# A change to a kernel

A Trainium2 kernel in raw Bass. Each change is traced through the code before it is run; then its result is given, and at the end why.

## The inputs

From the reference program:

~~~python
kernel_name = 'mk_xattn_ffn_d2_seqx_r8_c9b1b0'
~~~

The reference program's inputs, by name, type and shape:

~~~text
x: float32 [4, 512, 128]
ctx_768: float32 [4, 77, 96]
L0_xattn_Wq: float32 [128, 128]
L0_xattn_bq: float32 [128]
L0_xattn_Wk: float32 [96, 128]
L0_xattn_bk: float32 [128]
L0_xattn_Wv: float32 [96, 128]
L0_xattn_bv: float32 [128]
L0_xattn_Wo: float32 [128, 128]
L0_xattn_bo: float32 [128]
L0_ffn_Ws1: float32 [128, 64]
L0_ffn_Ws2: float32 [64, 128]
L0_ffn_W1: float32 [8, 128, 64]
L0_ffn_W2: float32 [8, 64, 128]
L0_ffn_Wr: float32 [128, 8]
L1_xattn_Wq: float32 [128, 128]
L1_xattn_bq: float32 [128]
L1_xattn_Wk: float32 [96, 128]
L1_xattn_bk: float32 [128]
L1_xattn_Wv: float32 [96, 128]
L1_xattn_bv: float32 [128]
L1_ffn_Ws: float32 [128, 8]
L1_ffn_bs: float32 [8]
L1_ffn_W1: float32 [8, 128, 512]
L1_ffn_b1: float32 [8, 512]
L1_ffn_W2: float32 [8, 512, 128]
L1_ffn_b2: float32 [8, 128]
~~~

## The kernel

This version passes the check below. Parts that the changes do not touch are left out, as marked.

~~~python
from contextlib import ExitStack
import numpy as np
import concourse.bass as bass
from concourse import mybir
F32 = mybir.dt.float32
BF16 = mybir.dt.bfloat16
F16 = mybir.dt.float16
I32 = mybir.dt.int32
U16 = mybir.dt.uint16
ALU = mybir.AluOpType
ACT = mybir.ActivationFunctionType
X = mybir.AxisListType.X
P = 128
B, T, D = 4, 512, 128
J = T // P
NT = B * J
NK, DC = 77, 96
H = 16
HD = D // H
HK = H * NK
G = 4
GH = H // G
GK = GH * NK
GC = -(-GK // P)
CW = -(-GK // GC)
CH = G * GC
WINDOW = max(c * CW % NK for c in range(GC)) + CW
GD = GH * HD
E, F = 8, 512
FC = F // P
CAP = B * T // E
SH = CAP // P
F0 = 64
EPS = 1e-5
CLAMP = 1e4
PART_MAX = 256.0
ROW = D + E
BITS = 30
HEAD_GROUPS = ((0, 6), (6, 6), (12, 4))
FAST, SLOTS = 2, CH
SKIP = 2
FIRST = float(np.array([((1 << FAST * SKIP) - 1) << (BITS - FAST * SKIP)], np.int32).view(np.float32)[0])
def chunk_rows(c):
    return min(CW, GK - c * CW)
def constants():
    r = np.arange(P)
    ident = np.eye(P, dtype=np.float32)
    head_mask = (r[:, None] // HD == np.arange(H)[None]).astype(np.float32)
    part_mask = (r[:, None] % GD // HD == np.arange(GH)[None]).astype(np.float32)
    rows = np.arange(GC)[None, :, None] * CW + r[:, None, None]
    own_head = (rows // NK == np.arange(GD)[None, None] // HD) & (r[:, None, None] < CW) & (rows < GK)
    value_mask = own_head.astype(np.float32).reshape(P, GC * GD)
    slot = np.stack([r + P * s for s in range(SH)], 1).astype(np.float32)
    c32 = np.concatenate([ident, head_mask, value_mask, slot], 1)
    prefix = (r[:, None] <= r[None]).astype(np.float32)
    same = r[:, None] // NT == r[None] // NT
    before = (same & (r[:, None] % NT < r[None] % NT)).astype(np.float32)
    ones = np.ones((P, P), np.float32)
    same = same.astype(np.float32)
    slots = np.broadcast_to(np.arange(CAP, dtype=np.float32), (P, CAP))
    neg = -1.0 * (np.arange(HK)[None] // NK == np.arange(H)[:, None]).astype(np.float32)
    c16 = np.ascontiguousarray(np.concatenate([ident, prefix, before, ones, same, slots], 1).view(np.uint16)[:, 1::2])
# ... lines 63 to 71 left out
def program(nc, a, out):
    NSTEP = BITS // FAST
    K = 1 << FAST
    with ExitStack() as ctx:
        def sb(name, shape, dt=F32):
            return ctx.enter_context(nc.sbuf_tensor(name, shape, dt))
        def sem(name):
            return ctx.enter_context(nc.semaphore(name))
        gather_rows = nc.dram_tensor("gather_rows", (B * T, ROW), F32).ap()
        psum = ctx.enter_context(nc.psum_tensor("psum", [P, 8, 512], F32))
        bank = [psum[:, i, :] for i in range(8)]
        NV = GC * GD
        c32 = sb("c32", [P, P + H + NV + SH + E + GH])
        ident = c32[:, 0:P]
        head_mask = c32[:, P:P + H]
        value_mask = c32[:, P + H:P + H + NV].rearrange("p (c d) -> p c d", c=GC)
        slot_no = c32[:, P + H + NV:P + H + NV + SH]
        own = c32[:, P + H + NV + SH:P + H + NV + SH + E]
        part_mask = c32[:, P + H + NV + SH + E:]
        c16 = sb("c16", [P, 5 * P + CAP], BF16)
        neg_head = sb("neg_head", [P, HK], BF16)
        ident16, prefix, before, ones16, same16 = (c16[:, i * P:(i + 1) * P] for i in range(5))
        slots16 = c16[:, 5 * P:5 * P + CAP]
        tile_rows = sb("tile_rows", [P, E], F16)
# ... lines 96 to 157 left out
        passing = sb("passing", [P, K, P], BF16)
        survivors = sb("survivors", [P, K, K])
        count16 = sb("count16", [P, K], BF16)
        pre = sb("pre", [P, P], BF16)
        base = sb("base", [P, 3])
        past = sb("past", [P, CAP], BF16)
        onehot = sb("onehot", [P, CAP], BF16)
        cum = sb("cum", [P, P], BF16)
        cumx = sb("cumx", [P, E, P], BF16)
        le = sb("le", [P, SH, E // 2, P], BF16)
        pcount = sb("pcount", [P, SH, E])
        idx = sb("idx", [P, SH, E], I32)
        xin = pT[:, 0, 0:5, :].rearrange("p a t -> p (a t)")[:, 0:E * SH * ROW].rearrange("p (e s n) -> p e s n", e=E, s=SH)
        xinT = sb("xinT", [P, 2, CAP])
        suspect = sb("suspect", [P, 6])
        scratch = xnT[:, 0, 0:E * NT]
        suspect16 = sb("suspect16", [P, 1], BF16)
        flag = sb("flag", [1, 1], I32)
        hg = pT[:, 1, 0:4, :].rearrange("p a t -> p (a t)").rearrange("p (u c n) -> p u c n", u=2, c=FC)
        y = pT[:, 1, 4:8, :].rearrange("p a t -> p (a t)").rearrange("p (e s n) -> p e s n", e=E, s=SH)
        S_ps, ST_ps = bank[0:2], bank[2:4]
        tail2_ps, tail1_ps, prep_ps = bank[4], bank[5:7], bank[7]
        def logits(ps):
            return ps[:, 0:J * E].rearrange("p (j e) -> p j e", j=J)
        v_ps = prep_ps[0:CW, 0:GC * D]
        mT_ps = prep_ps[0:H, 0:256].bitcast(BF16)
        O_ps, den_ps = tail1_ps
        k4_ps, q4_ps = psum[:, 0:G, 0:B * NK], psum[:, G:2 * G, :]
        ld_x = [sem(f"ld_x{b}") for b in range(B)]
        ld_ctx, ld_c32, ld_c16, ld_kv, ld_q, ld_bo = (sem(n) for n in ("ld_ctx", "ld_c32", "ld_c16", "ld_kv", "ld_q", "ld_bo"))
        ld_neg, ld_k, ld_q0, ld_bq = sem("ld_neg"), sem("ld_k"), sem("ld_q0"), sem("ld_bq")
        ld_ffn, ld_rt, ld_rc, ld_b1, ld_b2 = (sem(n) for n in ("ld_ffn", "ld_rt", "ld_rc", "ld_b1", "ld_b2"))
        ld_w = [sem(f"ld_w{e}") for e in range(E)]
        out_base, out_add = sem("out_base"), sem("out_add")
        rows_out = [sem(f"rows_out{b}") for b in range(B)]
        got = [sem(f"got{e}") for e in range(E)]
        ones_set, ctxT_ps_done, ctxT_done = sem("ones_set"), sem("ctxT_ps_done"), sem("ctxT_done")
        kT_ps_done, kT_done, w_k4_done, w_q4_done = (sem(n) for n in ("kT_ps_done", "kT_done", "w_k4_done", "w_q4_done"))
        k4_ps_done, k_hi_done, k_lo_done, k_stack_done = (sem(n) for n in ("k4_ps_done", "k_hi_done", "k_lo_done", "k_stack_done"))
        q4_ps_done, q4_hi_done, q4_lo_done, b_q4_done = (sem(n) for n in ("q4_ps_done", "q4_hi_done", "q4_lo_done", "b_q4_done"))
        q_hi_done, q_lo_done = sem("q_hi_done"), sem("q_lo_done")
        q_stack_done = [sem(f"q_stack_done{b}") for b in range(B)]
        v_ps_done, v8_done = sem("v_ps_done"), sem("v8_done")
# ... lines 201 to 218 left out
        probT_ps_done, part_ps_done, chosenT_done = sem("probT_ps_done"), sem("part_ps_done"), sem("chosenT_done")
        chosen_done, chosenT_ps_done, pre_done, base_ps_done, cumx_done, idx_ps_done, idx_done = (
            sem(n) for n in ("chosen_done", "chosenT_ps_done", "pre_done", "base_ps_done", "cumx_done", "idx_ps_done", "idx_done"))
        xinT_ps_done, xinT_done, h_ps_done, gelu_done, y_ps_done, y_done = (
            sem(n) for n in ("xinT_ps_done", "xinT_done", "h_ps_done", "gelu_done", "y_ps_done", "y_done"))
        half_set, zeroed = sem("half_set"), sem("zeroed")
        suspect_done, flag_ps_done, flag_done, turn = sem("suspect_done"), sem("flag_ps_done"), sem("flag_done"), sem("turn")
        eq_done, rank_ps_done, ld_g = sem("eq_done"), sem("rank_ps_done"), sem("ld_g")
        dve_chain, pool_chain = sem("dve_chain"), sem("pool_chain")
        UNITS = B + 1
        halves = ((0, J // 2, (bank[2], bank[3]), bank[5]), (J // 2, J, (bank[0], bank[1]), bank[7]))
        def units(t):
            return [(t, 0, J, tail1_ps, tail2_ps)] if t < B - 1 else [(t + k, *half) for k, half in enumerate(halves)]
        def layer1_slot(t, s):
            if t == B - 2 and s >= 7:
                return s + 3
            return s if t < B - 1 else s - 2
        def router1_slot(t, s):
            return s + 3 if t == B - 2 else s
        def last_unit(t):
            return t + len(units(t))
        def tokens(dram, b):
            return dram[b].rearrange("(p j) d -> p j d", j=J)
        PREFIX = (("fetch", 4), ("rstd0", 2), ("norm0", 1), ("turn0", 1), ("turned0", 1), ("query", 1), ("queried", 1), ("score", 3))
        NAN = PREFIX + (("nan", 6),)
        TILE = PREFIX + (
# ... lines 245 to 254 left out
        LOADS = 32
        NAN_N, TILE_N = sum(n for _, n in NAN), sum(n for _, n in TILE)
        AFTER_NAN = LOADS + NT * NAN_N
        FLAGGED = 5
        TURNS_ALL = AFTER_NAN + FLAGGED + NT * TILE_N
        class Turns:
            def __init__(self, eng, stages, name, at):
                self.eng, self.at, self.k = eng, at + sum(n for _, n in stages[:[m for m, _ in stages].index(name)]), 0
            def __call__(self, held=True):
                self.eng.wait_ge(turn, self.at + self.k)
                if not held and self.eng is nc.vector:
                    self.eng.memset(idle[:, 0:1], 0.0)
                if not held and self.eng is nc.gpsimd:
                    self.eng.tensor_tensor(idle[:, 1:2], half_neg[:, 0:1], half_neg[:, 0:1], ALU.add)
                self.k += 1
            def end(self, ins):
                ins.then_inc(turn, 1)
# ... lines 272 to 287 left out
        def start_general(eng):
            if eng is nc.vector:
                eng.wait_ge(out_add, 16 * SH * E)
                eng.memset(spans["w"][:, HK:], 0.0).then_inc(half_set, 1)
                eng.memset(finite, 1.0).then_inc(half_set, 1)
                eng.wait_ge(half_set, 3)
            if eng is nc.sync:
                eng.wait_ge(y_done, E)
                eng.wait_ge(out_add, 16 * SH * E)
                eng.dma_start(g_w1.rearrange("p (e f) -> p e f", e=E), a["L0_ffn_W1"].rearrange("e d f -> d e f")).then_inc(turn, 16)
                eng.dma_start(g_w2, a["L0_ffn_W2"].rearrange("e f d -> f e d")).then_inc(ld_g, 16)
                eng.wait_ge(ld_g, 16)
                eng.wait_ge(turn, 16)
                for _ in range(16):
                    eng.sem_inc(turn, 1)
        def prefix_stages(eng, stages, at, i):
            if eng is nc.vector:
                go = Turns(eng, stages, "fetch", at)
                go(); go.end(eng.tensor_copy(spans["x"], x[:, bass.ds(i, 1), :].rearrange("p o d -> p (o d)")))
                go(); go.end(eng.tensor_tensor(kbd, kT[:, bass.ds(i // J, 1), :].broadcast_to([P, H, NK]),
                                               head_mask.unsqueeze(2).broadcast_to([P, H, NK]), ALU.mult))
                layer_stats(eng, go)
# ... lines 310 to 312 left out
                go(); go.end(eng.tensor_scalar(spans["q"], bank[1][:, 0:P], b_q[:, 0:1], None, ALU.add))
            if eng is nc.gpsimd:
                layer_rstd(eng, Turns(eng, stages, "rstd0", at))
            if eng is nc.tensor:
# ... lines 317 to 327 left out
        def layer_stats(eng, go):
            go(); go.end(eng.bn_stats(spans["stats"], spans["x"]))
            go(held=False); go.end(eng.bn_aggr(spans["mv"], spans["stats"]))
        def layer_rstd(eng, go):
            go(held=False); go.end(eng.tensor_scalar(spans["ve"], spans["mv"][:, 1:2], EPS, None, ALU.add))
            go(); go.end(eng.tensor_tensor(spans["rstd"], spans["ve"], half_neg[:, 0:1], ALU.pow))
        def normalised(eng, go, to):
            go(); go.end(eng.tensor_scalar(to, spans["x"], spans["mv"][:, 0:1], spans["rstd"], ALU.subtract, ALU.mult))
        def find_nan(eng, i):
            at = LOADS + i * NAN_N
            prefix_stages(eng, NAN, at, i)
            if eng is nc.vector:
                go = Turns(eng, NAN, "nan", at)
                w = spans["w"][:, 0:HK]
                for g, (h0, n) in enumerate(HEAD_GROUPS):
                    go(); go.end(eng.tensor_copy(w[:, h0 * NK:(h0 + n) * NK], bank[2 + g][:, 0:n * NK]))
                go(); go.end(eng.tensor_tensor(w, w, w, ALU.is_equal))
                go(); go.end(eng.tensor_reduce(spans["one"][:, 0:1], w, X, ALU.min))
                go(); go.end(eng.tensor_tensor(finite, finite, spans["one"][:, 0:1], ALU.min))
        def count_nan(eng):
            if eng is nc.vector:
                eng.wait_ge(turn, AFTER_NAN)
                eng.tensor_scalar(suspect16[:], finite, -1.0, 1.0, ALU.mult, ALU.add).then_inc(turn, 1)
                eng.wait_ge(turn, AFTER_NAN + 2)
                eng.tensor_scalar(nan_seen, bank[0][:, 0:1], 0.5, None, ALU.is_gt).then_inc(turn, 1)
                eng.wait_ge(turn, AFTER_NAN + 3)
                eng.tensor_scalar(keep, nan_seen, -1.0, 1.0, ALU.mult, ALU.add).then_inc(turn, 1)
                eng.wait_ge(turn, AFTER_NAN + 4)
                eng.tensor_scalar(uniform, nan_seen, 1.0 / NK, None, ALU.mult).then_inc(turn, 1)
            if eng is nc.tensor:
                eng.wait_ge(turn, AFTER_NAN + 1)
                eng.matmul(bank[0][:, 0:1], ones16, suspect16[:], start=True, stop=True).then_inc(turn, 1)
        def run_tile(eng, i):
            at = AFTER_NAN + FLAGGED + i * TILE_N
            prefix_stages(eng, TILE, at, i)
            def stage(name):
                return Turns(eng, TILE, name, at)
            if eng is nc.vector:
# ... lines 366 to 379 left out
                go(); go.end(eng.tensor_copy(spans["k1"][:, 0:NK], k1T[:, bass.ds(i // J, 1), :].rearrange("p o k -> p (o k)")))
                go(); go.end(eng.tensor_copy(spans["v1"][0:NK, :], v1[:, bass.ds(i // J, 1), :].rearrange("p o k -> p (o k)")))
                go(); go.end(eng.tensor_tensor(spans["x"], spans["x"], bo_rows[:], ALU.add))
                go = stage("add_att")
# ... lines 384 to 387 left out
                go(); go.end(eng.tensor_copy(spans["lg"], bank[1][:, 0:E]))
                go(held=False); go.end(eng.max(spans["top"], spans["lg"]))
                go(); go.end(eng.tensor_tensor(spans["a"][:, 0:1], spans["top"][:, 1:2], spans["top"][:, 0:1], ALU.subtract))
                go = stage("route_weights")
# ... lines 392 to 427 left out
                go(); go.end(eng.tensor_scalar(spans["b"], spans["row"][:, D:ROW], 0.0, None, ALU.max))
                go(); go.end(eng.tensor_tensor(prob[:, :, bass.ds(i, 1)], spans["a"].unsqueeze(2), spans["b"].unsqueeze(2), ALU.add))
            if eng is nc.gpsimd:
                for n in (1, 2, 3):
                    layer_rstd(eng, stage(f"rstd{n}"))
# ... lines 433 to 445 left out
                def turned(name, b, src, rows=P):
                    go = stage(name)
                    go(); go.end(eng.transpose(bank[b][0:rows, 0:P], src, ident))
                def product(name, to, lhsT, rhs):
                    go = stage(name)
                    go(); go.end(eng.matmul(to, lhsT, rhs, start=True, stop=True))
# ... lines 452 to 466 left out
                def one(name, to, src, func=ACT.Copy, **more):
                    go = stage(name)
                    go(); go.end(eng.activation(to, src, func, **more))
# ... lines 470 to 485 left out
            if eng is nc.sync:
                go = stage("store")
                go()
                eng.dma_start(out.rearrange("b (p j) d -> p b j d", j=J)[:, bass.ds(i // J, 1), bass.ds(i % J, 1), :],
                              spans["x"].rearrange("p (a b d) -> p a b d", a=1, b=1)).then_inc(turn, 16)
                eng.dma_start(gather_rows.rearrange("(b p j) n -> p b j n", b=B, j=J)[:, bass.ds(i // J, 1), bass.ds(i % J, 1), :],
                              spans["row"].rearrange("p (a b d) -> p a b d", a=1, b=1)).then_inc(turn, 16)
        block = ctx.enter_context(nc.Block())
        @block.sync
        def _(sp):
            sp.dma_start(x[:, 0:J, :], tokens(a["x"], 0)).then_inc(ld_x[0], 16)
            sp.dma_start(w_q[:, 0, :], a["L0_xattn_Wq"]).then_inc(ld_q0, 16)
            sp.dma_start(x[:, J:2 * J, :], tokens(a["x"], 1)).then_inc(ld_x[1], 16)
            sp.dma_start(c16[:].bitcast(U16), a["c_bf16"]).then_inc(ld_c16, 16)
            sp.wait_ge(zeroed, 1)
            sp.dma_start(neg_head[0:H, :].bitcast(U16), a["c_neg"]).then_inc(ld_neg, 16)
            for b in range(2, B):
                sp.dma_start(x[:, b * J:(b + 1) * J, :], tokens(a["x"], b)).then_inc(ld_x[b], 16)
            for n, w in ((1, "L1_xattn_Wq"), (2, "L0_xattn_Wo")):
                sp.dma_start(w_q[:, n, :], a[w]).then_inc(ld_q, 16)
            sp.dma_start(b_q[:, 1:2], a["L1_xattn_bq"].rearrange("(d o) -> d o", o=1)).then_inc(ld_q, 16)
            sp.dma_start(bo_rows[:], a["L0_xattn_bo"].rearrange("(o d) -> o d", o=1).broadcast_to([P, D])).then_inc(ld_bo, 16)
            sp.dma_start(w_s1[:], a["L0_ffn_Ws1"]).then_inc(ld_ffn, 16)
            sp.dma_start(w_s2[:], a["L0_ffn_Ws2"]).then_inc(ld_ffn, 16)
            sp.dma_start(w_r[:, 0, :], a["L0_ffn_Wr"]).then_inc(ld_rt, 16)
            sp.dma_start(w_r[:, 1, :], a["L1_ffn_Ws"]).then_inc(ld_rt, 16)
            sp.dma_start(bs_rows[:], a["L1_ffn_bs"].rearrange("(o d) -> o d", o=1).broadcast_to([P, E])).then_inc(ld_rt, 16)
            sp.dma_start(tile_rows[:], a["c_rows"]).then_inc(ld_rc, 16)
            sp.dma_start(bit_steps[:], a["c_bits"]).then_inc(ld_rc, 16)
            sp.dma_start(b1_rows[:], a["L1_ffn_b1"].rearrange("e (c p) -> (e c) p", p=P)).then_inc(ld_b1, 16)
            sp.dma_start(b2_rows[:], a["L1_ffn_b2"].rearrange("(o e) d -> o e d", o=1).broadcast_to([P, E, D])).then_inc(ld_b2, 16)
            def stack_queries(b):
                for r, (part, split) in enumerate(((q_hi, q_hi_done), (q_hi, q_hi_done), (q_lo, q_lo_done), (q_lo, q_lo_done))):
                    if r % 2 == 0:
                        sp.wait_ge(split, b)
                    for g in range(G):
                        sp.dma_start(q_stack[r * GD:(r + 1) * GD, b, g, :],
                                     part[g * GD:(g + 1) * GD, b % 2, :]).then_inc(q_stack_done[b], 16)
            stack_queries(1)
            for ph in range(B + 3):
                if ph + 2 < B:
                    stack_queries(ph + 2)
                if ph == B - 1:
                    for e in range(E):
                        sp.dma_start(w1[:, e, :], a["L1_ffn_W1"][e]).then_inc(ld_w[e], 16)
                        sp.dma_start(w2[:, e, :, :], a["L1_ffn_W2"][e].rearrange("(c p) d -> p c d", p=P)).then_inc(ld_w[e], 16)
                b = ph - 3
                if 0 <= b:
                    sp.wait_ge(prob_done, last_unit(b))
                    sp.dma_start(gather_rows[b * T:(b + 1) * T, :].rearrange("(p j) n -> p j n", j=J),
                                 xrow[:, b % 2, :, :]).then_inc(rows_out[b], 16)
                b = ph - 2
                if 0 <= b < B:
                    sp.wait_ge(res3_done, last_unit(b))
                    sp.dma_start(tokens(out, b), res[:, b * J:(b + 1) * J, :]).then_inc(out_base, 16)
            sp.wait_ge(out_base, 16 * B)
            sp.wait_ge(flag_done, 1)
            with sp.If(sp.value_load(flag[0:1, 0:1], min_val=0, max_val=1) > 0):
                start_general(sp)
                with sp.Fori(0, NT) as i:
                    run_tile(sp, i)
                sp.wait_ge(turn, TURNS_ALL)
        @block.scalar
        def _(act):
            act.dma_start(ctx_in[:], a["ctx_768"].rearrange("b k c -> k b c")).then_inc(ld_ctx, 16)
            act.dma_start(c32[:], a["c_f32"]).then_inc(ld_c32, 16)
            act.dma_start(w_kv[0:DC, 0, :], a["L0_xattn_Wk"]).then_inc(ld_k, 16)
            act.dma_start(w_kv[DC:DC + 1, 0, :], a["L0_xattn_bk"].rearrange("(o d) -> o d", o=1)).then_inc(ld_k, 16)
            act.dma_start(b_q[:, 0:1], a["L0_xattn_bq"].rearrange("(d o) -> d o", o=1)).then_inc(ld_bq, 16)
            def copy_T(n, u, ps, j0=0, j1=J):
                cols = slice(j0 * P, j1 * P)
                act.wait_ge(xnT_ps_done[n], u + 1)
                nc.scalar.copy(xnT[:, n, cols], ps[:, cols]).then_inc(xnT_done[n], 1)
            act.wait_ge(ctxT_ps_done, 1)
            act.wait_ge(ones_set, 1)
            for o in range(0, WINDOW, NK):
                n = min(NK, WINDOW - o)
                ins = nc.scalar.copy(ctxT[0:DC, :, o:o + n],
                                     tail1_ps[1][0:DC, 0:B * NK].rearrange("p (b k) -> p b k", b=B)[:, :, 0:n])
            ins.then_inc(ctxT_done, 1)
            copy_T(0, 0, prep_ps)
            for u in range(2):
                act.wait_ge(k4_ps_done, u + 1)
                nc.scalar.activation(k_parts[:, 2 * u:2 * u + 2].rearrange("p g b k -> p g (b k)"), k4_ps[:, 2 * u:2 * u + 2, :], ACT.Copy,
# ... lines 570 to 576 left out
            def q_high(b):
                act.wait_ge(q_ps_done, b)
                if b >= 3:
                    act.wait_ge(q_stack_done[b - 2], 256)
                nc.scalar.activation(q_hi[:, b % 2, :], prep_ps[:, :], ACT.Identity, bias=b_q[:, 0:1]).then_inc(q_hi_done, 1)
            copy_T(0, 1, prep_ps)
            q_high(1)
            for ph in range(B + 3):
                b = ph
                for s in range(SLOTS):
# ... lines 587 to 634 left out
                    for u, j0, j1, _, ps in units(t) if 0 <= t < B else ():
                        if s == router1_slot(t, 0):
                            copy_T(3, u, ps, j0, j1)
                        if s == router1_slot(t, 1):
                            act.wait_ge(sub2_done, u + 1)
                            nc.scalar.activation(lg[:, t % 2, j0:j1], lg[:, t % 2, j0:j1], ACT.Exp).then_inc(exp2_done, 1)
            def experts(again):
                for e in range(E):
                    n = again * E + e
                    act.wait_ge(xinT_ps_done, n + 1)
                    nc.scalar.copy(xinT[:, e % 2, :], bank[e % 2][:, 0:CAP]).then_inc(xinT_done, 1)
                    if n >= 2:
                        act.wait_ge(y_ps_done, n - 1)
                    for c in range(FC):
                        act.wait_ge(h_ps_done, n * FC + c + 1)
                        nc.scalar.activation(hg[:, e % 2, c, :], bank[2 + c][:, 0:CAP], ACT.Gelu_apprx_tanh,
                                             bias=b1[:, e * FC + c:e * FC + c + 1]).then_inc(gelu_done, 1)
            act.wait_ge(b1_done, 1)
            experts(0)
            act.wait_ge(flag_done, 1)
            with act.If(act.value_load(flag[0:1, 0:1], min_val=0, max_val=1) > 0):
                with act.Fori(0, NT) as i:
                    find_nan(act, i)
                with act.Fori(0, NT) as i:
                    run_tile(act, i)
                experts(1)
        @block.tensor
        def _(pe):
            def transposes(n, b, ps, j0=0, j1=J):
                src = xrow[:, b % 2, :, 0:D] if n == 3 else xn[:, n]
                for j in range(j0, j1):
                    ins = pe.transpose(ps[:, j * P:(j + 1) * P], src[:, j, :], ident)
                ins.then_inc(xnT_ps_done[n], 1)
            def prep_T(b):
                pe.wait_ge(xn_done[0], b + 1)
                if b == 1:
                    pe.wait_ge(q4_lo_done, 2)
                if b >= 2:
                    pe.wait_ge(mT_done, b - 1)
                if b >= 3:
                    pe.wait_ge(v8_done, b - 2)
                transposes(0, b, prep_ps)
            def prep_q(b):
                pe.wait_ge(xnT_done[0], b + 1)
                pe.matmul(prep_ps[:, :], w_q[:, 0, :], xnT[:, 0, :], start=True, stop=True).then_inc(q_ps_done, 1)
# ... lines 680 to 701 left out
            def values(b):
                for c in range(GC):
                    o = c * CW % NK
                    ins = pe.matmul(v_ps[:, c * D:(c + 1) * D], ctxT[:, b, o:o + CW], w_kv[:, 1, :], start=True, stop=True)
                ins.then_inc(v_ps_done, 1)
            def scores_T(b, s):
# ... lines 708 to 713 left out
                pe.matmul(ST_ps[s % 2][0:n, :], k_stack[:, b, g].rearrange("p h k -> p (h k)")[:, o:o + n], q_stack[:, b, g, :],
                          start=True, stop=False)
                pe.matmul(ST_ps[s % 2][0:n, :], neg_head[:, g * GK + o:g * GK + o + n], mT[:, b % 2, :], start=False,
                          stop=True).then_inc(st_ps_done, 1)
# ... lines 718 to 762 left out
            for ph in range(B + 3):
                b = ph
                for s in range(SLOTS):
# ... lines 766 to 862 left out
                    for u, j0, j1, _, ps in units(t) if 0 <= t < B else ():
# ... lines 864 to 866 left out
                        if s == router1_slot(t, 1):
# ... lines 868 to 870 left out
                            ins.then_inc(lg1_ps_done, 1)
            def threshold(again):
                pe.transpose(bank[7][:, 0:P], prob[:].rearrange("p e t -> p (e t)"), ident).then_inc(probT_ps_done, 1)
                for i in range(0 if again else SKIP, NSTEP):
                    pe.wait_ge(ge_done, i - SKIP + 1 + again * NSTEP)
                    pe.matmul(bank[6][:, 0:K], same16, count16[:], start=True, stop=True).then_inc(cnt_ps_done, 1)
            def indices(again):
                pe.wait_ge(pre_done, again + 1)
                pe.matmul(bank[6][:, 0:1], before, pre[:, P - 1:P], start=True, stop=True)
                pe.matmul(bank[6][:, 1:2], same16, pre[:, P - 1:P], start=True, stop=True).then_inc(base_ps_done, 1)
                for g in range(2):
                    pe.wait_ge(cumx_done, 2 * again + g + 1)
                    for h in range(SH):
                        oh = onehot[:, h * P:(h + 1) * P]
                        if g == 0:
                            pe.matmul(bank[4 + h][:, 0:E], oh, tile_rows[:], start=True, stop=True)
                        pe.matmul(bank[2 * h + g][:, :], oh, cumx[:, 4 * g:4 * g + 4, :].rearrange("p e t -> p (e t)"), start=True,
                                  stop=True).then_inc(idx_ps_done, 1)
            def rows_T(again, e):
                n = again * E + e
                pe.wait_ge(got[e], 16 * SH * (again + 1))
                if e >= 2:
                    pe.wait_ge(xinT_done, n - 1)
                else:
                    pe.wait_ge(idx_done, 2 * again + 2)
                for h in range(SH):
                    ins = pe.transpose(bank[e % 2][:, h * P:(h + 1) * P], xin[:, e, h, 0:D], ident)
                ins.then_inc(xinT_ps_done, 1)
            def experts(again):
                rows_T(again, 0)
                for e in range(E):
                    n = again * E + e
                    pe.wait_ge(xinT_done, n + 1)
                    pe.wait_ge(ld_w[e], 32)
                    for c in range(FC):
                        if n >= 1:
                            pe.wait_ge(gelu_done, (n - 1) * FC + c + 1)
                        pe.matmul(bank[2 + c][:, 0:CAP], w1[:, e, c * P:(c + 1) * P], xinT[:, e % 2, :], start=True,
                                  stop=True).then_inc(h_ps_done, 1)
                    if e + 1 < E:
                        rows_T(again, e + 1)
                    if n >= 2:
                        pe.wait_ge(y_done, n - 1)
                    for h in range(SH):
                        for c in range(FC):
                            if h == 0:
                                pe.wait_ge(gelu_done, n * FC + c + 1)
                            ins = pe.matmul(bank[6 + e % 2][:, h * P:(h + 1) * P], hg[:, e % 2, c, h * P:(h + 1) * P], w2[:, e, c, :],
                                            start=(c == 0), stop=(c == FC - 1))
                    ins.then_inc(y_ps_done, 1)
            pe.wait_ge(prob_done, UNITS)
            threshold(0)
            indices(0)
            experts(0)
            pe.wait_ge(suspect_done, 1)
            pe.matmul(bank[0][0:1, 0:1], ones16[:, 0:1], suspect16[:], start=True, stop=True).then_inc(flag_ps_done, 1)
            pe.wait_ge(flag_done, 1)
            with pe.If(pe.value_load(flag[0:1, 0:1], min_val=0, max_val=1) > 0):
                with pe.Fori(0, NT) as i:
                    find_nan(pe, i)
                count_nan(pe)
                with pe.Fori(0, NT) as i:
                    run_tile(pe, i)
                pe.wait_ge(turn, TURNS_ALL)
                threshold(1)
                pe.wait_ge(chosenT_done, 1)
                pe.transpose(bank[6][:, 0:P // 2].bitcast(BF16), chosenT[:], ident16)
                pe.transpose(bank[7][:, 0:P // 2].bitcast(BF16), passing[:, 0, :], ident16).then_inc(part_ps_done, 1)
                pe.wait_ge(eq_done, 1)
                pe.matmul(bank[6][:, 0:E * B], prefix, eqb[:], start=True, stop=True)
                pe.matmul(bank[7][:, 0:E * B], ones16, eqb[:], start=True, stop=True)
                pe.matmul(bank[7][:, E * B:E * B + E], ones16, gtb[:], start=True, stop=True).then_inc(rank_ps_done, 1)
                pe.wait_ge(chosen_done, 1)
                pe.transpose(bank[6][:, 0:P // 2].bitcast(BF16), chosen[:].rearrange("p e t -> p (e t)"), ident16).then_inc(chosenT_ps_done, 1)
                indices(1)
                experts(1)
        @block.vector
        def _(dve):
            count = [0]
            def settle(ins):
                count[0] += 1
                ins.then_inc(dve_chain, 1)
                dve.wait_ge(dve_chain, count[0])
            def ln_stats(n, src, j0=0, j1=J):
                for j in range(j0, j1):
                    ins = dve.bn_stats(stats[:, n, j, :], src[:, j, :])
                settle(ins)
                for j in range(j0, j1):
                    ins = dve.bn_aggr(mv[:, n, j, :], stats[:, n, j, :])
                ins.then_inc(var_done[n], 1)
            def ln_apply(n, u, src, dst, j0=0, j1=J):
                dve.wait_ge(rstd_done[n], u + 1)
                for j in range(j0, j1):
                    ins = dve.tensor_scalar(dst[:, j, :], src[:, j, :], mv[:, n, j, 0:1], rstd[:, n, j:j + 1],
                                            ALU.subtract, ALU.mult)
                ins.then_inc(xn_done[n], 1)
            def rtiles(b):
                return res[:, b * J:(b + 1) * J, :]
# ... lines 969 to 978 left out
            def ln3_apply(t):
                if t >= 2:
                    dve.wait_ge(rows_out[t - 2], 16)
                for u, j0, j1, _, _ in units(t):
                    ln_apply(3, u, rtiles(t), xrow[:, t % 2, :, 0:D], j0, j1)
            def ln0_stats(b):
                dve.wait_ge(ld_x[b], 16)
                ln_stats(0, x[:, b * J:(b + 1) * J, :])
            def ln0_apply(b):
                src = x[:, b * J:(b + 1) * J, :]
                if b >= 1:
                    dve.wait_ge(xnT_ps_done[0], b)
                ln_apply(0, b, src, xn[:, 0])
            def q_low(b):
                dve.wait_ge(q_hi_done, b)
                if b >= 3:
                    dve.wait_ge(q_stack_done[b - 2], 256)
                dve.scalar_tensor_tensor(q_lo[:, b % 2, :], prep_ps[:, :], b_q[:, 0:1], q_hi[:, b % 2, :], ALU.add,
                                         ALU.subtract).then_inc(q_lo_done, 1)
            def maxima(b, j, groups=range(G)):
                for g in groups:
                    u = (b * J + j) * G + g
                    dve.wait_ge(s_ps_done, u + 1)
                    dve.tensor_reduce(mrow[:, b % 2, j, g * GH:(g + 1) * GH], S_ps[u % 2][:, 0:GK].rearrange("p (h k) -> p h k", h=GH),
                                      X, ALU.max).then_inc(max_done, 1)
            def maxima_out(b):
                dve.wait_ge(mT_ps_done, b + 1)
                dve.tensor_copy(mT[0:H, b % 2, :], mT_ps).then_inc(mT_done, 1)
                dve.tensor_reduce(reach[:, b:b + 1], mrow[:, b % 2].rearrange("p j h -> p (j h)"), X, ALU.max,
                                  apply_absolute_value=True)
            def values_out(b):
                dve.wait_ge(v_ps_done, b + 1)
                for c in range(GC):
                    ins = dve.tensor_tensor(v8[0:CW, b, c], v_ps[:, c * D:(c + 1) * D].rearrange("p (g d) -> p g d", g=G),
                                            value_mask[0:CW, c, :].unsqueeze(1).broadcast_to([CW, G, GD]), ALU.mult)
                ins.then_inc(v8_done, 1)
            def normalise(b):
                dve.wait_ge(o_ps_done, b + 1)
                for _, j0, j1, _, _ in units(b):
                    cols = slice(j0 * P, j1 * P)
                    settle(dve.reciprocal(rden[:, cols], den_ps[:, cols]))
                    dve.tensor_tensor(attT[:, cols], O_ps[:, cols], rden[:, cols], ALU.mult).then_inc(attT_done, 1)
            with nc.allow_low_precision("a shift of the exponent that numerator and denominator share"):
# ... lines 1022 to 1061 left out
                for ph in range(B + 3):
                    b = ph
                    for s in range(SLOTS):
# ... lines 1065 to 1138 left out
                        if 0 <= t < B and t != B - 2 and s == 10:
                            ln3_apply(t)
                def threshold(again):
                    bits = bit_steps[:].rearrange("p (i k) -> p i k", k=K)
                    dve.memset(count16[:], float(CAP))
                    settle(dve.memset(follow[:], 0.0 if again else FIRST))
                    first = 0 if again else SKIP
                    dve.tensor_tensor(cand[:].bitcast(I32), follow[:, 0, :].bitcast(I32), bits[:, first, :], ALU.bitwise_or)
                    dve.wait_ge(probT_ps_done, again + 1)
                    settle(dve.tensor_copy(probT[:], bank[7][:, 0:P]))
                    for i in range(first, NSTEP):
                        for k in range(1, K):
                            ins = dve.tensor_scalar(passing[:, k, :], probT[:], cand[:, k:k + 1], None, ALU.is_ge, ALU.add,
                                                    accum_out=count16[:, k:k + 1])
                        ins.then_inc(ge_done, 1)
                        settle(dve.tensor_tensor(follow[:].bitcast(I32), cand[:].bitcast(I32).unsqueeze(2).broadcast_to([P, K, K]),
                                                 bits[:, i + 1, :].unsqueeze(1).broadcast_to([P, K, K]), ALU.bitwise_or))
                        dve.wait_ge(cnt_ps_done, i - SKIP + 1 + again * NSTEP)
                        settle(dve.scalar_tensor_tensor(survivors[:], bank[6][:, 0:K].unsqueeze(2).broadcast_to([P, K, K]), CAP - 0.5,
                                                        follow[:], ALU.is_ge, ALU.mult))
                        settle(dve.tensor_reduce(cand[:], survivors[:].rearrange("p j k -> p k j"), X, ALU.max))
                def indices(again):
                    dve.tensor_tensor_scan(pre[:], ones16, chosenT[:], 0.0, ALU.mult, ALU.add).then_inc(pre_done, 1)
                    dve.wait_ge(base_ps_done, again + 1)
                    settle(dve.tensor_copy(base[:, 0:1], bank[6][:, 0:1]))
                    dve.tensor_scalar(base[:, 2:3], bank[6][:, 1:2], float(CAP), None, ALU.is_equal)
                    settle(dve.tensor_tensor(base[:, 1:2], pre[:, P - 1:P], base[:, 0:1], ALU.add))
                    dve.tensor_scalar(cum[:], pre[:], base[:, 0:1], None, ALU.add)
                    settle(dve.tensor_scalar(past[:], slots16, base[:, 1:2], None, ALU.is_ge))
                    dve.scalar_tensor_tensor(onehot[:], slots16, base[:, 0:1], past[:], ALU.is_ge, ALU.subtract)
                    for e in range(E):
                        ins = dve.tensor_scalar(cumx[:, e, :], cum[:], own[:, e:e + 1], None, ALU.mult)
                        if e % 4 == 3:
                            ins.then_inc(cumx_done, 1)
                    for g in range(2):
                        es = slice(4 * g, 4 * g + 4)
                        for h in range(SH):
                            dve.wait_ge(idx_ps_done, (2 * again + g) * SH + h + 1)
                            ins = dve.tensor_scalar(le[:, h, :, :], bank[2 * h + g][:, :].rearrange("p (e t) -> p e t", e=4),
                                                    slot_no[:, h:h + 1], None, ALU.is_le)
                        settle(ins)
                        settle(dve.tensor_reduce(pcount[:, :, es], le[:], X, ALU.add))
                        for h in range(SH):
                            ins = dve.scalar_tensor_tensor(idx[:, h, es], pcount[:, h, es], float(J), bank[4 + h][:, es],
                                                           ALU.mult, ALU.add)
                        ins.then_inc(idx_done, 1)
                def experts(again):
                    for e in range(E):
                        dve.wait_ge(y_ps_done, again * E + e + 1)
                        settle(dve.tensor_tensor(y[:, e], bank[6 + e % 2][:, 0:CAP].rearrange("p (h d) -> p h d", h=SH),
                                                 b2_rows[:, e, :].unsqueeze(1).broadcast_to([P, SH, D]), ALU.add))
                        dve.tensor_tensor(y[:, e], y[:, e], xin[:, e, :, D + e].unsqueeze(2).broadcast_to([P, SH, D]),
                                          ALU.mult).then_inc(y_done, 1)
                dve.wait_ge(ld_rc, 32)
                dve.wait_ge(prob_done, UNITS)
# ... lines 1194 to 1196 left out
                settle(dve.tensor_reduce(suspect[:, 0:1], reach[:], X, ALU.max))
                settle(dve.tensor_scalar(suspect[:, 0:1], suspect[:, 0:1], 0.98 * CLAMP, None, ALU.is_gt))
                def any_false(ok, column):
                    settle(dve.tensor_reduce(suspect[:, column:column + 1], ok, X, ALU.min))
                    settle(dve.tensor_scalar(suspect[:, column:column + 1], suspect[:, column:column + 1], -1.0, 1.0, ALU.mult, ALU.add))
                settle(dve.tensor_reduce(suspect[:, 1:2], kT[:].rearrange("p b k -> p (b k)"), X, ALU.max, apply_absolute_value=True))
                settle(dve.tensor_reduce(suspect[:, 5:6], w_q[:, 0, :], X, ALU.max, apply_absolute_value=True))
                settle(dve.tensor_scalar(suspect[:, 5:6], suspect[:, 5:6], float(D), None, ALU.mult))
                settle(dve.tensor_tensor(suspect[:, 1:2], suspect[:, 1:2], suspect[:, 5:6], ALU.max))
                settle(dve.tensor_tensor(suspect[:, 1:2], suspect[:, 1:2], b_q[:, 0:1], ALU.max))
                settle(dve.tensor_scalar(suspect[:, 5:6], b_q[:, 0:1], -1.0, None, ALU.mult))
                settle(dve.tensor_tensor(suspect[:, 1:2], suspect[:, 1:2], suspect[:, 5:6], ALU.max))
                settle(dve.tensor_scalar(suspect[:, 1:2], suspect[:, 1:2], PART_MAX, None, ALU.is_gt))
                pr = prob[:].rearrange("p e t -> p (e t)")
                settle(dve.tensor_tensor(scratch, pr, pr, ALU.is_equal))
                any_false(scratch, 2)
                settle(dve.tensor_tensor(scratch[:, 0:NT], top0[:, :, 0], top0[:, :, 1], ALU.subtract))
                settle(dve.tensor_scalar(scratch[:, 0:NT], scratch[:, 0:NT], 16.0, None, ALU.is_lt))
                any_false(scratch[:, 0:NT], 3)
                settle(dve.tensor_scalar(suspect[:, 4:5], base[:, 2:3], -1.0, 1.0, ALU.mult, ALU.add))
                dve.tensor_reduce(suspect16[:], suspect[:, 0:5], X, ALU.max).then_inc(suspect_done, 1)
                dve.wait_ge(ld_b2, 16)
                experts(0)
                dve.wait_ge(flag_ps_done, 1)
                dve.tensor_scalar(flag[:], bank[0][0:1, 0:1], 0.5, None, ALU.is_gt).then_inc(flag_done, 1)
                dve.wait_ge(flag_done, 1)
                with dve.If(dve.value_load(flag[0:1, 0:1], min_val=0, max_val=1) > 0):
                    dve.wait_ge(y_ps_done, E)
                    start_general(dve)
                    with dve.Fori(0, NT) as i:
                        find_nan(dve, i)
                    count_nan(dve)
                    with dve.Fori(0, NT) as i:
                        run_tile(dve, i)
                    dve.wait_ge(turn, TURNS_ALL)
                    threshold(1)
                    eq = ge[:, 0]
                    gt = ge[:, 1]
                    settle(dve.tensor_scalar(chosenT[:], probT[:], cand[:, 0:1], None, ALU.is_equal))
                    dve.tensor_scalar(passing[:, 0, :], probT[:], cand[:, 0:1], None, ALU.is_gt).then_inc(chosenT_done, 1)
                    dve.wait_ge(part_ps_done, 1)
                    settle(dve.tensor_copy(eq.rearrange("p e t -> p (e t)"), bank[6][:, 0:P // 2].bitcast(BF16)))
                    settle(dve.tensor_copy(gt.rearrange("p e t -> p (e t)"), bank[7][:, 0:P // 2].bitcast(BF16)))
                    settle(dve.tensor_reduce(eqb[:].rearrange("p (e b) -> p e b", e=E), eq.rearrange("p e (b j) -> p e b j", b=B), X, ALU.add))
                    dve.tensor_reduce(gtb[:], gt, X, ALU.add).then_inc(eq_done, 1)
                    dve.wait_ge(rank_ps_done, 1)
# ... lines 1243 to 1258 left out
                    indices(1)
                    experts(1)
        @block.gpsimd
        def _(pool):
            count = [0]
            def settle(ins):
                count[0] += 1
                ins.then_inc(pool_chain, 1)
                pool.wait_ge(pool_chain, count[0])
            def ln_rstd(n, u, j0=0, j1=J):
                js = slice(j0, j1)
                pool.wait_ge(var_done[n], u + 1)
                settle(nc.gpsimd.tensor_scalar(ve[:, n, js], mv[:, n, js, 1], EPS, None, ALU.add))
                nc.gpsimd.tensor_tensor(rstd[:, n, js], ve[:, n, js], half_neg[:, js], ALU.pow).then_inc(rstd_done[n], 1)
            def ln_rstds(n, t):
                for u, j0, j1, _, _ in units(t) if 0 <= t < B else ():
                    ln_rstd(n, u, j0, j1)
            def stack_keys(b):
                nc.gpsimd.tensor_tensor(k_stack[:, b], k_parts[:, :, b, :].unsqueeze(2).broadcast_to([P, G, GH, NK]),
                                        part_mask.unsqueeze(1).unsqueeze(3).broadcast_to([P, G, GH, NK]), ALU.mult).then_inc(k_stack_done, 1)
            def residual(b):
                nc.gpsimd.tensor_tensor(res[:, b * J:(b + 1) * J, :], x[:, b * J:(b + 1) * J, :],
                                        bo_rows[:].unsqueeze(1).broadcast_to([P, J, D]), ALU.add).then_inc(res0_done, 1)
            pool.wait_ge(half_set, 1)
            ln_rstd(0, 0)
            ln_rstd(0, 1)
            pool.wait_ge(k_lo_done, 2)
            pool.wait_ge(ld_c32, 16)
            stack_keys(0)
            for n, (w, bias) in enumerate((("L0_xattn_Wv", "L0_xattn_bv"), ("L1_xattn_Wk", "L1_xattn_bk"), ("L1_xattn_Wv", "L1_xattn_bv"))):
                pool.dma_start(w_kv[0:DC, n + 1, :], a[w]).then_inc(ld_kv, 16)
                pool.dma_start(w_kv[DC:DC + 1, n + 1, :], a[bias].rearrange("(o d) -> o d", o=1)).then_inc(ld_kv, 16)
            ln_rstd(0, 2)
            stack_keys(1)
            pool.wait_ge(ld_bo, 16)
            residual(0)
            for ph in range(B + 2):
                if ph + 1 < B:
                    residual(ph + 1)
                    if ph >= 1:
                        stack_keys(ph + 1)
                ln_rstds(1, ph - 1)
                if ph + 3 < B:
                    ln_rstd(0, ph + 3)
                if ph == B:
                    ln_rstds(2, ph - 1)
                    ln_rstds(3, ph - 2)
                else:
                    ln_rstds(3, ph - 2)
                    ln_rstds(2, ph - 1)
            flat = out.rearrange("b t d -> (b t) d")
            def experts(again):
                for e in range(E):
                    pool.wait_ge(idx_done, 2 * again + e // 4 + 1)
                    for h in range(SH):
                        nc.gpsimd.indirect_dma_start(xin[:, e, h, :], None, gather_rows, bass.IndirectOffsetOnAxis(idx[:, h, e:e + 1], 0),
                                                     bounds_check=B * T - 1, oob_is_err=False).then_inc(got[e], 16)
                for e in range(E):
                    n = again * E + e
                    pool.wait_ge(y_done, n + 1)
                    if n >= 1:
                        pool.wait_ge(out_add, 16 * SH * n)
                    for h in range(SH):
                        nc.gpsimd.indirect_dma_start(flat, bass.IndirectOffsetOnAxis(idx[:, h, e:e + 1], 0), y[:, e, h, :], None,
                                                     bounds_check=B * T - 1, oob_is_err=True, compute_op=ALU.add).then_inc(out_add, 16)
                pool.wait_ge(out_add, 16 * SH * E * (again + 1))
            for b in range(B):
                pool.wait_ge(rows_out[b], 16)
            pool.wait_ge(out_base, 16 * B)
            pool.wait_ge(o_ps_done, B)
            experts(0)
            pool.wait_ge(flag_done, 1)
            with pool.If(pool.value_load(flag[0:1, 0:1], min_val=0, max_val=1) > 0):
                start_general(pool)
                with pool.Fori(0, NT) as i:
                    find_nan(pool, i)
                with pool.Fori(0, NT) as i:
                    run_tile(pool, i)
                experts(1)
_INS = ["x", "ctx_768", "L0_xattn_Wq", "L0_xattn_bq", "L0_xattn_Wk", "L0_xattn_bk", "L0_xattn_Wv", "L0_xattn_bv",
        "L0_xattn_Wo", "L0_xattn_bo", "L0_ffn_Ws1", "L0_ffn_Ws2", "L0_ffn_W1", "L0_ffn_W2", "L0_ffn_Wr",
        "L1_xattn_Wq", "L1_xattn_bq", "L1_xattn_Wk", "L1_xattn_bk", "L1_xattn_Wv", "L1_xattn_bv",
        "L1_ffn_Ws", "L1_ffn_bs", "L1_ffn_W1", "L1_ffn_b1", "L1_ffn_W2", "L1_ffn_b2"]
def kernel(**inputs):
    import concourse.bacc as bacc
    from concourse.bass_utils import run_bass_kernel_spmd
    nc = bacc.Bacc("TRN2", target_bir_lowering=False, num_devices=1)
    arrays, args = {}, {}
    for name, v in [(n, np.ascontiguousarray(inputs[n])) for n in _INS] + list(constants().items()):
        arrays[f"in_{name}"] = v
        args[name] = nc.dram_tensor(f"in_{name}", v.shape, mybir.dt.from_np(v.dtype), kind="ExternalInput").ap()
    out = nc.dram_tensor("out_0", (B, T, D), F32, kind="ExternalOutput").ap()
    program(nc, args, out)
    r = run_bass_kernel_spmd(nc, [arrays], core_ids=[0])
    return r.results[0]["out_0"]
~~~

## The check

Each version is built for the chip and then run in the instruction-level simulator with its race detector on. The run must end, and the outputs must be finite and agree with the reference within bounds. A version can fail by a data race, a semaphore race, a deadlock, NaN or inf, wrong values, a read of memory that it has not written, or a refusal by the build. The simulator fills memory that was never written with NaN and refuses most reads of bytes that still belong to an earlier tile.

## Change 1, to the kernel above

~~~diff
--- before.py
+++ after.py
@@ -38,6 +38,7 @@
 BITS = 30
 HEAD_GROUPS = ((0, 6), (6, 6), (12, 4))
 FAST, SLOTS = 2, CH
+LEAD = 4
 SKIP = 2
 FIRST = float(np.array([((1 << FAST * SKIP) - 1) << (BITS - FAST * SKIP)], np.int32).view(np.float32)[0])
 def chunk_rows(c):
@@ -176,6 +177,7 @@
         hg = pT[:, 1, 0:4, :].rearrange("p a t -> p (a t)").rearrange("p (u c n) -> p u c n", u=2, c=FC)
         y = pT[:, 1, 4:8, :].rearrange("p a t -> p (a t)").rearrange("p (e s n) -> p e s n", e=E, s=SH)
         S_ps, ST_ps = bank[0:2], bank[2:4]
+        flag_ps = bank[7][0:1, 511:512]
         tail2_ps, tail1_ps, prep_ps = bank[4], bank[5:7], bank[7]
         def logits(ps):
             return ps[:, 0:J * E].rearrange("p (j e) -> p j e", j=J)
@@ -545,6 +547,7 @@
                 with sp.Fori(0, NT) as i:
                     run_tile(sp, i)
                 sp.wait_ge(turn, TURNS_ALL)
+            sp.wait_ge(out_add, 16 * SH * E)
         @block.scalar
         def _(act):
             act.dma_start(ctx_in[:], a["ctx_768"].rearrange("b k c -> k b c")).then_inc(ld_ctx, 16)
@@ -907,6 +910,9 @@
                             pe.wait_ge(gelu_done, (n - 1) * FC + c + 1)
                         pe.matmul(bank[2 + c][:, 0:CAP], w1[:, e, c * P:(c + 1) * P], xinT[:, e % 2, :], start=True,
                                   stop=True).then_inc(h_ps_done, 1)
+                    if n == 0:
+                        pe.wait_ge(suspect_done, 1)
+                        pe.matmul(flag_ps, ones16[:, 0:1], suspect16[:], start=True, stop=True).then_inc(flag_ps_done, 1)
                     if e + 1 < E:
                         rows_T(again, e + 1)
                     if n >= 2:
@@ -922,8 +928,6 @@
             threshold(0)
             indices(0)
             experts(0)
-            pe.wait_ge(suspect_done, 1)
-            pe.matmul(bank[0][0:1, 0:1], ones16[:, 0:1], suspect16[:], start=True, stop=True).then_inc(flag_ps_done, 1)
             pe.wait_ge(flag_done, 1)
             with pe.If(pe.value_load(flag[0:1, 0:1], min_val=0, max_val=1) > 0):
                 with pe.Fori(0, NT) as i:
@@ -1215,10 +1219,10 @@
                 any_false(scratch[:, 0:NT], 3)
                 settle(dve.tensor_scalar(suspect[:, 4:5], base[:, 2:3], -1.0, 1.0, ALU.mult, ALU.add))
                 dve.tensor_reduce(suspect16[:], suspect[:, 0:5], X, ALU.max).then_inc(suspect_done, 1)
+                dve.wait_ge(flag_ps_done, 1)
+                dve.tensor_scalar(flag[:], flag_ps, 0.5, None, ALU.is_gt).then_inc(flag_done, 1)
                 dve.wait_ge(ld_b2, 16)
                 experts(0)
-                dve.wait_ge(flag_ps_done, 1)
-                dve.tensor_scalar(flag[:], bank[0][0:1, 0:1], 0.5, None, ALU.is_gt).then_inc(flag_done, 1)
                 dve.wait_ge(flag_done, 1)
                 with dve.If(dve.value_load(flag[0:1, 0:1], min_val=0, max_val=1) > 0):
                     dve.wait_ge(y_ps_done, E)
@@ -1307,34 +1311,43 @@
                     ln_rstds(3, ph - 2)
                     ln_rstds(2, ph - 1)
             flat = out.rearrange("b t d -> (b t) d")
-            def experts(again):
-                for e in range(E):
-                    pool.wait_ge(idx_done, 2 * again + e // 4 + 1)
-                    for h in range(SH):
-                        nc.gpsimd.indirect_dma_start(xin[:, e, h, :], None, gather_rows, bass.IndirectOffsetOnAxis(idx[:, h, e:e + 1], 0),
-                                                     bounds_check=B * T - 1, oob_is_err=False).then_inc(got[e], 16)
-                for e in range(E):
-                    n = again * E + e
-                    pool.wait_ge(y_done, n + 1)
-                    if n >= 1:
-                        pool.wait_ge(out_add, 16 * SH * n)
-                    for h in range(SH):
-                        nc.gpsimd.indirect_dma_start(flat, bass.IndirectOffsetOnAxis(idx[:, h, e:e + 1], 0), y[:, e, h, :], None,
-                                                     bounds_check=B * T - 1, oob_is_err=True, compute_op=ALU.add).then_inc(out_add, 16)
-                pool.wait_ge(out_add, 16 * SH * E * (again + 1))
+            def gather(again, e):
+                pool.wait_ge(idx_done, 2 * again + e // 4 + 1)
+                for h in range(SH):
+                    nc.gpsimd.indirect_dma_start(xin[:, e, h, :], None, gather_rows, bass.IndirectOffsetOnAxis(idx[:, h, e:e + 1], 0),
+                                                 bounds_check=B * T - 1, oob_is_err=False).then_inc(got[e], 16)
+            def scatter(again, e):
+                n = again * E + e
+                pool.wait_ge(y_done, n + 1)
+                if n >= 1:
+                    pool.wait_ge(out_add, 16 * SH * n)
+                for h in range(SH):
+                    nc.gpsimd.indirect_dma_start(flat, bass.IndirectOffsetOnAxis(idx[:, h, e:e + 1], 0), y[:, e, h, :], None,
+                                                 bounds_check=B * T - 1, oob_is_err=True, compute_op=ALU.add).then_inc(out_add, 16)
+            def experts(again, first, last):
+                for e in range(first, last):
+                    if e == 0:
+                        for ahead in range(LEAD):
+                            gather(again, ahead)
+                    scatter(again, e)
+                    if e + LEAD < E:
+                        gather(again, e + LEAD)
             for b in range(B):
                 pool.wait_ge(rows_out[b], 16)
             pool.wait_ge(out_base, 16 * B)
             pool.wait_ge(o_ps_done, B)
-            experts(0)
+            experts(0, 0, E - 2)
             pool.wait_ge(flag_done, 1)
-            with pool.If(pool.value_load(flag[0:1, 0:1], min_val=0, max_val=1) > 0):
+            general = pool.value_load(flag[0:1, 0:1], min_val=0, max_val=1)
+            experts(0, E - 2, E)
+            with pool.If(general > 0):
                 start_general(pool)
                 with pool.Fori(0, NT) as i:
                     find_nan(pool, i)
                 with pool.Fori(0, NT) as i:
                     run_tile(pool, i)
-                experts(1)
+                experts(1, 0, E)
+                pool.wait_ge(out_add, 2 * 16 * SH * E)
 _INS = ["x", "ctx_768", "L0_xattn_Wq", "L0_xattn_bq", "L0_xattn_Wk", "L0_xattn_bk", "L0_xattn_Wv", "L0_xattn_bv",
         "L0_xattn_Wo", "L0_xattn_bo", "L0_ffn_Ws1", "L0_ffn_Ws2", "L0_ffn_W1", "L0_ffn_W2", "L0_ffn_Wr",
         "L1_xattn_Wq", "L1_xattn_bq", "L1_xattn_Wk", "L1_xattn_bk", "L1_xattn_Wv", "L1_xattn_bv",
~~~

### Trace

1. The hunks, in order.
- `LEAD = 4`: a constant for Pool's gather order.
- `flag_ps = bank[7][0:1, 511:512]`: a new name in PSUM bank 7, partition 0, last fp32 column.
- Sync: `sp.wait_ge(out_add, 16 * SH * E)` after its `If`.
- Tensor `experts`: at `n == 0`, a wait on `suspect_done` and the flag matmul into bank 7, before `rows_T(again, 1)`.
- Tensor, after `experts(0)`: the old wait and the bank 0 flag matmul go.
- Vector: the flag read and `flag_done` move ahead of `experts(0)`.
- Pool: gathers and scatters are interleaved (`xin`, `y`, `idx`, `got`, `out_add`). The flag load comes before the last two scatters, and the closing `out_add` wait is now only in the general branch.

2. Constants: E=8, CAP=4·512/8=256, SH=2, FC=4, ROW=136. One expert adds 32 to `out_add`, and the whole pass adds 256. The new Sync wait is for 16·2·8=256.

3. Is the new matmul legal? `ones16[:, 0:1]` is bf16 [128,1] and `suspect16` is bf16 [128,1], giving a [1,1] fp32 output in PSUM. Column 511 is inside the 512-column bank. Vector reads it as one PSUM input and writes `flag` in SBUF as int32. The operands are those of the old instruction; only the output's bank and column change, and 511·4=2044 is 4-byte aligned.

4. Who writes `suspect16` first? `dve.tensor_reduce(suspect16[:], ...).then_inc(suspect_done, 1)`, followed by PE's `wait_ge(suspect_done, 1)`. Can PE's earlier wait block Vector? Before `suspect_done`, the printed Vector lines need `idx_ps_done` up to 4, which `indices(0)` on PE supplies before `experts(0)`, then only settled SBUF work. After it Vector waits for `flag_ps_done`, which PE gives without anything further from Vector. No cycle.

5. Earlier users of bank 7. The last is the probT transpose, read by `dve.tensor_copy(probT[:], bank[7][:, 0:P])`. That copy is settled before the first `ge_done`, and PE's threshold matmuls wait for `ge_done`. The flag matmul is therefore after that read.

6. Later users of bank 7. Expert 0 puts y in bank 6. Expert 1 puts y in `bank[6 + 1][:, h * P:(h + 1) * P]`, columns 0..255 of bank 7. Column 511 is disjoint, so no byte is shared. `start=True` there clears written-bits over the bank, but by the Trainium skill's PSUM page only bits, not data, and nothing accumulates on column 511. The flag value survives.

7. Is Vector's read of bank 7 ordered before PE's expert 1 write there? For n=1 the guard `if n >= 2: pe.wait_ge(y_done, n - 1)` does not fire. The n=1 waits are `got[1]`, `got[2]`, `idx_done` 2, `xinT_done` up to 2, `ld_w[1]`, and `gelu_done` up to 8; Scalar's side needs `xinT_ps_done` and `h_ps_done`. None comes from Vector after its flag read. At semaphore level, the read of column 511 and the write of columns 0..255 are unordered. The first tie is n=2, which waits for `y_done` 1.

8. Does that meet a collision? The PSUM page says two engines in one bank and quadrant at once raise an error, even at different addresses. So overlap in time is what matters. Vector's next instruction after `suspect_done` is the wait on `flag_ps_done`, so it is parked there when the matmul completes, with a one-element read to do. PE must first transpose two blocks for expert 1, run eight y matmuls of expert 0 gated by four Gelu passes, run four h matmuls gated by Scalar's copy and by gelu, and then wait for `gelu_done` 5. Those are several cross-engine rounds against one element. The bytes are disjoint and the times are far apart, but the margin is timing rather than a semaphore. It stays the weak point.

9. Pool gathers. Trip e=0: gathers 0,1,2,3 (all need `idx_done` 1), scatter 0 waits for `y_done` 1, then gather 4 waits for `idx_done` 2. Trip e=3: scatter 3, gather 7. Trips 4 and 5: scatters only. Second call: scatters 6 and 7. All eight gathers and eight scatters are issued once.

10. Can PE starve? `rows_T` for expert 4 needs `got[4]`, issued after scatter 0, which needs `y_done` 1. PE asks for it inside expert 3, after expert 2's y matmuls, and `y_done` 1 needs only expert 0's y. Expert 7's gather follows scatter 3, needing `y_done` 4, while PE asks inside expert 6. Scatter 3 also waits for `out_add` 96, from earlier DMAs. No cycle.

11. Do gathers clash with scatters? A gather writes `xin[:, e]` in `pT[:, 0, 0:5]`: 8·2·136=2176 of 2560 elements. A scatter reads `y` in `pT[:, 1, 4:8]` and adds into `out`; gathers read `gather_rows`. The regions are disjoint, and each expert has its own `xin` slot and `got[e]`. The stale-attention guards `rows_out`, `out_base` and `o_ps_done` still precede everything.

12. `out_add` counts. Scatter n waits for 32·n, the total of all earlier scatters, so the accumulating DMAs of different experts stay serial. The two halves of one expert share an increment as before, with the full 32 waited for by the next. For n=7 the wait is 224.

13. The removed Pool wait for 256. In the unflagged path Pool now ends after issuing scatter 7; Sync's new wait for 256 can only be met by all sixteen DMAs, so the program cannot end early. Sync reaches it after the flag branch, and Pool needs nothing from Sync then.

14. Flagged path. Vector and Sync still wait for 256 in `start_general`; Pool's stages start from `turn`, and Sync's sixteen `sem_inc` calls follow its 256 wait. Scatter n=8 waits for 256 and the end waits for 512. Gathers need `idx_done` 3 (experts 0 to 3) or 4 (experts 4 to 7), given after the general pass. Sync's trailing 256 is already met.

15. The flag loads. Each engine waits for `flag_done` 1 before `value_load`. Pool loads into `general`, issues experts 6 and 7, then branches; `flag` is written once. Pool's `flag_done` arrives early because Vector increments it before `experts(0)`.

16. Bank 0 loses its flag user, so nothing reads it under the old meaning. In `find_nan`, bank use stays behind `turn`.

17. Weighing. The counts, the gather order and the end wait all close. The riskiest new access is Vector's `flag_ps` read in bank 7 against expert 1's y matmul in that bank. Disjoint columns close its bytes, and the parked `dve.wait_ge(flag_ps_done, 1)` puts the read long before the write, though no semaphore orders them. If the checker orders whole banks, a data race is the outcome; on the bytes and the times, a pass is the likelier forecast.

Verdict before the run: it passes the check (chance of passing: 60 in 100).

### Result

The version failed with a data race.

~~~text
PsumBankConflict: PSUM bank conflict (core 0): PE WRITE(psum) and the earlier DVE READ(psum) both use PSUM bank 7, partitions 0-31, and nothing orders them: the earlier instruction is DVE instruction #544 and engine PE is only synchronized with DVE instructions through #543.
Prior Instruction I-3193 : DVE TensorScalarPtr wait:S[flag_ps_done]>=1 out=[dt.int32@flag_set:[[1, 1], [1, 1]]] in=[dt.float32@psum_set+4095:[[4096, 1], [1, 1]], 0.5] op0=AluOpType.is_gt reverse0=False op1=AluOpType.bypass reverse1=False apply_transpose=False is_tensor_scalar_addr=False is_scalar_tensor_tensor=False is_tensor_tensor_scan=False negate_second_output=False  update:S[flag_done]++1
Current Instruction I-1597 :  PE Matmult wait:S[gelu_done]>=5 out=[dt.float32@psum_set+3584:[[4096, 128], [1, 128]]] in=[dt.float32@w2_set+512:[[4096, 128], [1, 128]], dt.float32@pT_set+7168:[[12288, 128], [1, 128]]] start_tensor_calc=True stop_tensor_calc=False tile_size=(128, 128) tile_position=(0, 0) 
~~~

## Trying a fix

Step 7 already found the missing order. DVE instruction #544 is the `flag_ps` read, and the PE write in bank 7 waiting for `gelu_done` 5 is expert 1's first y matmul. PE knows DVE only through #543, `suspect_done`. PE needs `flag_done` before that write.

~~~diff
--- before.py
+++ after.py
@@ -918,4 +918,6 @@
                     if n >= 2:
                         pe.wait_ge(y_done, n - 1)
+                    if n == 1:
+                        pe.wait_ge(flag_done, 1)
                     for h in range(SH):
                         for c in range(FC):
~~~

`flag_done` 1 is the completion of DVE's read, so expert 1's write in bank 7 now follows it. Vector needs only `flag_ps_done` for that read, and PE gives it in expert 0, so no cycle arises. No count changes. Later bank 7 writes follow in PE order. The remaining risk is a second fault in the moved Pool DMAs or the general branch, whose `out_add` and `turn` waits appear to close. Chance of passing: 89 in 100.

The patched version passed the check.

The pass confirms that the wait on `flag_done` closes the conflict that the check raised, and that the moved DMAs and end wait brought no fault on the path that the check's inputs take. The printed result does not show whether that path includes the general branch, whose `turn` stages lie partly in left-out lines. The patched version was not run on a chip. The patch cures the fault and keeps the whole change. It gives up only PE's freedom to start expert 1's y product before the flag read completes. A wait right after the flag matmul would also serve, but would hold expert 0's y product too.

## Why change 1 failed

The rule comes from the message and the Trainium skill's PSUM page alike: ordering goes by bank and 32-partition quadrant, not by bytes. Disjoint columns do not help.

In the kernel before the change the flag matmul and its read used bank 0 after `experts(0)`, with no later unflagged PE write there.

On trn2 an actual overlap raises `PSUM_COLLISION` and can corrupt the read. The missing order is real, though whether the two would overlap in time was not tested.

The trace in hindsight. Step 7 found the pair and the missing wait: "At semaphore level, the read of column 511 and the write of columns 0..255 are unordered." Step 8 then kept it only as a "weak point", letting a timing margin stand in for order. The race detector asks for a chain of semaphores; the PSUM page, which step 8 cites, says to guard by bank × quadrant. Step 17 named the outcome, "If the checker orders whole banks, a data race", and still forecast a pass. The absence, among PE's n=1 waits, of any Vector increment made at or after the flag read decided it before the run (`idx_done` 2 is Vector's, but comes before the read).

The rounds that step 8 lists do lie ahead of the write, but they bound nothing on Vector's side. Step 6's statement that the flag value survives the written-bit clear holds.

To carry over. When a small result is moved into a PSUM bank that a loop reuses, find the semaphore chain that orders its read before another engine's next write anywhere in that bank and quadrant, checking the early trips whose reuse guard is skipped; neither disjoint columns nor a long time gap replaces it.
